# A change to a kernel

A Trainium2 kernel in raw Bass. Each change is traced through the code before it is run; then its result is given, and at the end why.

## The inputs

From the reference program:

~~~python
kernel_name = 'mk_flamingo_gated_d1_seqx_r4_0bcec6'
~~~

The reference program's inputs, by name, type and shape:

~~~text
x: float32 [2, 512, 1024]
ctx_4096: float32 [2, 1024, 1024]
g_xattn: float32 [1]
g_ffn: float32 [1]
L0_xattn_x1_scale: float32 [1]
L0_xattn_x1_zp: float32 [1]
L0_xattn_x2_scale: float32 [1]
L0_xattn_x2_zp: float32 [1]
L0_ffn_W_base: float32 [1024, 1024]
L0_ffn_b_base: float32 [1024]
L0_ffn_W_gate: float32 [8, 1024]
L0_ffn_W_thr: float32 [1024]
L0_ffn_b_thr: float32 [1]
L0_ffn_A_w: float32 [8, 16, 1024]
L0_ffn_B_w: float32 [8, 1024, 16]
~~~

## The kernel

This version passes the check below. Parts that the changes do not touch are left out, as marked.

~~~python
from contextlib import ExitStack
import concourse.bass as bass
from concourse import mybir
F32 = mybir.dt.float32
# ... lines 5 to 10 stand in the diff
AX = mybir.AxisListType
P = 128
CENTRE = 128.0
EPS = 1e-5
SCALING = 2.0
MAX_THRESHOLD = 0.125
def gated_block(nc, x, ctx_in, g_x, g_f, x1_scale, x1_zp, x2_scale, x2_zp,
                W_base, b_base, W_gate, W_thr, b_thr, A_w, B_w, out):
    B, S, D = x.shape
    O = W_base.shape[0]
    E, R, _ = A_w.shape
    assert E * R == P and O == D
    KT = D // P
    MT = S // P
    T = B * MT
    H = 512
    NH = D // H
    KH = KT // NH
    CPH = KT // 2
    CPB = NH * CPH
    G = P + E + 1
    GP = G + G % 2
    WC = GP + O
    NP = 3
    step = -(-WC // (2 * NP)) * 2
    piece = [(i * step, min((i + 1) * step, WC)) for i in range(NP)]
    outp = [(max(GP - a, 0), max(a - GP, 0), b - max(a, GP)) for a, b in piece]
    NS = 6
    NW = 2
    NU = 3
    A1_AFTER = 3
    WH = O // P // NH
# ... lines 43 to 50 stand in the diff
    flips += [("ln", 0, 0), ("ln", 0, 1)] + late[:3]
    for t in range(T):
        if t == A1_AFTER:
# ... lines 54 to 60 stand in the diff
            flips += late[12:]
    flip_no = {key: n for n, key in enumerate(flips)}
    flip_bank_of, before_in_bank, last_in_bank = {}, {}, {}
    n_alternate = 0
# ... lines 65 to 70 stand in the diff
            i = 6 + n_alternate % 2
            n_alternate += 1
        flip_bank_of[key] = i
        before_in_bank[key] = last_in_bank.get(i)
        last_in_bank[i] = key
    copies = [k for k in flips if k[0] == "q1"]
    col_sums = [k for k in flips if k[0] == "cols"]
    reads = [k for k in flips if k[0] not in ("q1", "cols")]
    split_keys = [k for k in reads if k[0] != "rows"]
    copy_no = {key: n for n, key in enumerate(copies)}
    read_no = {key: n for n, key in enumerate(reads)}
    split_no = {key: n for n, key in enumerate(split_keys)}
# ... lines 83 to 86 left out
    with es:
        def sb(name, shape, dt=F32):
            return es.enter_context(nc.sbuf_tensor(name, shape, dt))
        def sem(name):
            return es.enter_context(nc.semaphore(name))
        xs = sb("xs", [P, T, D])
        q2 = sb("q2", [P, KT, D], BF16)
        ring = sb("ring", [P, NS, 2 * H])
        work = sb("work", [P, NW, D])
# ... lines 96 to 111 left out
        prm = sb("prm", [P, 8])
        con = sb("con", [P, 16])
        st = sb("st", [P, T, 2, 6])
        mv = sb("mv", [P, 2, T, 2])
        cf = sb("cf", [P, 2, T, 5])
        rt = sb("rt", [P, T])
        gt = sb("gt", [P, 2, 64])
        with nc.sbuf_tensor("landing", [P, KT * WC + 2 * O + 4 * D], F32) as landing:
            pass
        WTl = sb("WTl", [P, KT, WC], F32R)
        BTh = sb("BTh", [P, O], F32R)
        BTl = sb("BTl", [P, O], F32R)
        lnTh = sb("lnTh", [P, 2, D], F32R)
        lnTl = sb("lnTl", [P, 2, D], F32R)
        after_WTl = KT * WC
        own_home = {("ctx", c): landing[:, c * WC + GP:c * WC + GP + 2 * H] for c in range(CPB)}
        own_home["W", OWN_W] = landing[:, after_WTl:after_WTl + D]
# ... lines 129 to 134 stand in the diff
        S1, Z1, S2, Z2, GX, GF, BT_ = [prm[:, i:i + 1] for i in range(7)]
        prow = rt[0:1, :]
        ones_row = gt[0:1, :, :].rearrange("p a b -> p (a b)")
        (R1, R2, TGX, TGF, SS, CA, D1, D1C, RROW, BROW, NBT, Z1D, D2,
         ) = [con[:, i:i + 1] for i in range(13)]
        s_scales = sem("s_scales")
        s_param = sem("s_param")
        s_recip = sem("s_recip")
        s_bias = sem("s_bias")
        ones_ready = sem("ones_ready")
        scales_spread = sem("scales_spread")
        scales_copied = sem("scales_copied")
        params_spread = sem("params_spread")
        s_prm = sem("s_prm")
        x_loaded = [sem(f"x_loaded{t}") for t in range(T)]
        own_loaded = {key: sem(f"own_loaded_{key[0]}{key[1]}") for key in own_home}
        slot_loaded = [sem(f"slot_loaded{s}") for s in range(NS)]
        s_ident = sem("s_ident")
# ... lines 153 to 161 left out
        q1_ready = sem("q1_ready")
        ctx_affine = sem("ctx_affine")
        q2_ready = sem("q2_ready")
        flipped = sem("flipped")
        flip_hi = sem("flip_hi")
        col_added = sem("col_added")
        flip_read = sem("flip_read")
        q1T_copied = sem("q1T_copied")
        q1_transposed = [sem(f"q1_transposed{m}") for m in range(MT)]
        prod_ready = sem("prod_ready")
        x1_part = sem("x1_part")
        cols_scaled = sem("cols_scaled")
# ... lines 174 to 179 stand in the diff
        hw_ready = sem("hw_ready")
        b_regrouped = sem("b_regrouped")
        base_part = sem("base_part")
        xb_ready = sem("xb_ready")
        out_part = sem("out_part")
        gates_loaded = sem("gates_loaded")
        s_stored = sem("s_stored")
        block = es.enter_context(nc.Block())
        def source(key):
            kind, n = key
            dst = home(key)
            if kind == "ctx":
                b, h, k2 = n // CPB, n % CPB // CPH, n % CPH
# ... lines 193 to 196 left out
            if kind == "W":
                return dst, W_base[n * P:(n + 1) * P, :]
            if kind == "B":
                return (dst.rearrange("p (e c) -> p e c", e=E),
                        B_w.rearrange("e (p j) r -> p e (j r)", p=P))
        @block.sync
        def _(sp):
            def load_x(t):
                b, m = t // MT, t % MT
                sp.dma_start(xs[:, t, :], x[b, m * P:(m + 1) * P, :]).then_inc(x_loaded[t], 16)
            def load_own(key):
                dst, src = source(key)
# ... lines 209 to 216 stand in the diff
                        sp.wait_ge(b_regrouped, 1)
                    else:
                        last = (old[0], old[1], 0 if old[0] == "gates" else 1)
                        sp.wait_ge(flipped, flip_no[last] + 1)
                s = slot_of[key]
                if key[0] == "gates":
                    sp.dma_start(ring[0:E, s, :], W_gate).then_inc(slot_loaded[s], 16)
                    sp.dma_start(ring[E:E + 1, s, :], W_thr.rearrange("(a d) -> a d", a=1)).then_inc(gates_loaded, 16)
# ... lines 225 to 230 stand in the diff
                if m == 0:
                    sp.wait_ge(prod_ready, NH * MT)
                sp.dma_start(q1T[:, :, m * P:(m + 1) * P], q1[:, t % 2, :], transpose=True).then_inc(q1_transposed[m], 16)
            for t in range(MT):
                load_x(t)
            for c in range(CPB):
                load_own(("ctx", c))
            for n in range(NS):
                load(n)
            for o in range(OWN_W, O // P):
                load_own(("W", o))
            load_x(MT)
            load_x(MT + 1)
            load(NS)
# ... lines 245 to 263 stand in the diff
                        sp.dma_start(out[b, m * P:(m + 1) * P, c:c + n], xs[:, t, c:c + n]).then_inc(s_stored, 16)
            sp.wait_ge(s_stored, 16 * (T - 1 + NP))
        def arrived(eng, key):
            if key in own_home:
                eng.wait_ge(own_loaded[key], 16)
                return
            eng.wait_ge(slot_loaded[slot_of[key]], 16 * turn_of[key])
        def split_views(key):
            kind, n, i = key
            src = bank[flip_bank_of[key]]
            if kind == "hw":
                return src[:, 0:P], hwTh[:, :], hwTl[:, :]
            if kind == "ln":
                j = n % 2
                cols = slice(i * H, (i + 1) * H)
                return src[:, :], lnTh[:, j, cols], lnTl[:, j, cols]
# ... lines 280 to 282 left out
            if kind == "gates":
                s = src[:, 0:KT * 16].rearrange("p (k c) -> p k c", k=KT)[:, :, 0:E + 1]
                return s, WTh[:, :, P:G], WTl[:, :, P:G]
            c0 = 0 if kind == "A" else GP + n * P
# ... lines 287 to 291 left out
        def _(pool):
            n_step = [0]
            def link(ins):
                n_step[0] += 1
                ins.then_inc(pool_step, 1)
                pool.wait_ge(pool_step, n_step[0])
            nc.gpsimd.memset(ones_row[:, :], 1.0).then_inc(ones_ready, 1)
# ... lines 299 to 301 left out
            nc.gpsimd.tensor_copy(idb[:, :], idf[:, :]).then_inc(s_ident, 1)
            nc.gpsimd.memset(ones_b[:, :], 1.0).then_inc(s_ident, 1)
            nc.gpsimd.memset(ones_h[:, :], 1.0).then_inc(s_ident, 1)
            link(nc.gpsimd.memset(mhalf[:, :], -0.5))
            if GP > G:
                nc.gpsimd.memset(WTh[:, :, G:GP].bitcast(F32), 0.0).then_inc(s_ident, 1)
                nc.gpsimd.memset(WTl[:, :, G:GP].bitcast(F32), 0.0).then_inc(s_ident, 1)
# ... lines 309 to 321 left out
            def sum_k(c):
                b, h, k2 = c // CPB, c % CPB // CPH, c % CPH
                pool.wait_ge(q2_ready, c + 1)
                tiles = [q2[:, 2 * k2 + i, h * H:(h + 1) * H] for i in range(2)]
                if k2 == 0:
                    nc.gpsimd.tensor_tensor(colacc[:, h, :], tiles[0], tiles[1], ALU.add).then_inc(col_added, 1)
                    n_add[0] += 1
                else:
                    for tile in tiles:
# ... lines 331 to 333 left out
            def add_columns(batch):
                pool.wait_ge(q1_affine, (batch + 1) * MT)
                for b, h, m in [c for c in col_adds if c[0] == batch]:
                    pool.wait_ge(cols_scaled, col_sums.index(("cols", b, h)) + 1)
# ... lines 338 to 351 left out
            ln_coefs(0, MT)
            ln_coefs(0, MT + 1)
            pool.wait_ge(bias_scaled, 1)
            for t in range(T):
                if t == A1_AFTER:
                    add_columns(1)
                    for m in range(MT + 1, T):
                        ln_coefs(1, m)
                add_bias(t)
                if t == 0:
                    ln_coefs(1, 3)
# ... lines 363 to 372 stand in the diff
            for i, p in enumerate((x1_scale, x1_zp, x2_scale, x2_zp)):
                act.dma_start(prow[:, i:i + 1], p.rearrange("(a d) -> a d", a=1)).then_inc(s_scales, 16)
            for i, p in enumerate((g_x, g_f, b_thr)):
                act.dma_start(prow[:, 4 + i:5 + i], p.rearrange("(a d) -> a d", a=1)).then_inc(s_param, 16)
            def affine_q1(t):
                if t >= 2:
                    act.wait_ge(q1_ready, t - 1)
                act.wait_ge(coefs[0], t + 1)
                nc.scalar.activation(q1u[:, t % 2, :], xs[:, t, :], ACT.Identity, bias=cf[:, 0, t, 4:5],
                                     scale=cf[:, 0, t, 3:4]).then_inc(q1_affine, 1)
            def affine_ctx(c):
                arrived(act, ("ctx", c))
                s = home(("ctx", c))
                if c >= NU:
                    act.wait_ge(q2_ready, c - NU + 1)
                nc.scalar.activation(q2u[:, c % NU, :], s, ACT.Identity, bias=Z2, scale=R2).then_inc(ctx_affine, 1)
            def add_row_term(t):
                if t % MT == 0:
                    act.wait_ge(flip_read, read_no["rows", t // MT] + 1)
                act.wait_ge(ln_ready, t + 1)
                nc.scalar.activation(xs[:, t, :], xs[:, t, :], ACT.Identity, bias=rt[:, t:t + 1],
                                     scale=1.0).then_inc(row_added, 1)
            def scale_columns(b, h):
                act.wait_ge(flipped, flip_no["cols", b, h] + 1)
                act.wait_ge(s_const, 1)
                nc.scalar.activation(colbc[:, h * H:(h + 1) * H], bank[flip_bank_of["cols", b, h]][:, :],
                                     ACT.Identity, scale=D1C).then_inc(cols_scaled, 1)
            def split_hi(key):
                act.wait_ge(flipped, flip_no[key] + 1)
                if key[0] == "ln" and key[1] >= 2:
                    act.wait_ge(base_part, NP * (key[1] - 1))
                if key[0] == "hw" and key[1]:
                    act.wait_ge(base_part, NP * key[1])
# ... lines 406 to 417 stand in the diff
                act.wait_ge(g_ready, t + 1)
                act.wait_ge(max_ready, t + 1)
                nc.scalar.activation(gt[:, j, 2:3], g[:, G - 1:G], ACT.Exp, bias=NBT, scale=-1.0).then_inc(exp_ready, 1)
                nc.scalar.activation(gt[:, j, 8:8 + E], g[:, P:P + E], ACT.Exp, bias=gt[:, j, 1:2],
                                     accum_out=gt[:, j, 4:5]).then_inc(exp_ready, 1)
# ... lines 423 to 428 stand in the diff
            affine_q1(2)
# ... lines 430 to 437 stand in the diff
            for c in range(3, CPB):
                affine_ctx(c)
            scale_columns(0, 0)
            scale_columns(0, 1)
            for key in early:
                split_hi(key)
            normalise(0)
# ... lines 445 to 450 stand in the diff
            nc.scalar.activation(tb[:, :], tb[:, :], ACT.Identity, scale=TGF).then_inc(bias_scaled, 1)
            for t in range(T):
                if t + 1 == MT:
                    normalise(MT)
                if t == 0:
                    arrived(act, ("B", 0))
                    act.wait_ge(cols_added, NH * MT - len(own_col_adds))
                    act.wait_ge(x1_part, NH * MT)
                    nc.scalar.activation(colbc[:, :].rearrange("p (j e r) -> p e j r", j=8, e=E),
                                         ring[:, slot_of["B", 0], :].rearrange("p (e j r) -> p e j r", e=E, j=8),
                                         ACT.Identity, scale=SCALING).then_inc(b_regrouped, 1)
                gate_exps(t)
                add_row_term(t)
# ... lines 464 to 491 stand in the diff
                    scale_columns(1, 1)
        @block.vector
        def _(dve):
            n_step = [0]
            def link(ins):
                n_step[0] += 1
                ins.then_inc(dve_step, 1)
                dve.wait_ge(dve_step, n_step[0])
            def step(ins):
                n_step[0] += 1
                ins.then_inc(dve_step, 1)
            def copy_q1T(t):
                m = t % MT
                dve.wait_ge(flipped, flip_no["q1", t] + 1)
                nc.vector.tensor_copy(q1T[:, :, m * P:(m + 1) * P],
                                      bank[flip_bank_of["q1", t]][:, :].bitcast(BF16).rearrange("p (k c) -> p k c", k=KT)
                                      ).then_inc(q1T_copied, 1)
            def half_stats(i, t, h):
                b, m = t // MT, t % MT
                if i == 0:
                    dve.wait_ge(x_loaded[t], 16)
                else:
                    dve.wait_ge(x1_part, (b * NH + h) * MT + m + 1)
                    if (b, h, m) not in own_col_adds:
                        dve.wait_ge(cols_added, col_adds.index((b, h, m)) + 1)
                nc.vector.bn_stats(st[:, t, h, :], xs[:, t, h * H:(h + 1) * H]).then_inc(dve_step, 1)
                n_step[0] += 1
            def ln_moments(i, t, halves=range(NH)):
                for h in halves:
                    half_stats(i, t, h)
                ln_inputs(i, t)
# ... lines 523 to 528 left out
            def round_q1(t):
                dve.wait_ge(q1_affine, t + 1)
                if t >= MT + 2:
                    dve.wait_ge(q1_transposed[t - 2 - MT], 16)
                elif t >= 2:
                    dve.wait_ge(flipped, flip_no["q1", t - 2] + 1)
                nc.vector.tensor_scalar(q1[:, t % 2, :], q1u[:, t % 2, :], -CENTRE, None, ALU.add).then_inc(q1_ready, 1)
            def round_ctx(c):
                b, h, k2 = c // CPB, c % CPB // CPH, c % CPH
                dve.wait_ge(ctx_affine, c + 1)
                q = q2[:, 2 * k2:2 * k2 + 2, h * H:(h + 1) * H]
                if b:
                    dve.wait_ge(prod_ready, NH * MT)
                nc.vector.tensor_scalar(q, q2u[:, c % NU, :].rearrange("p (k n) -> p k n", k=2),
                                        -CENTRE, None, ALU.add).then_inc(q2_ready, 1)
            def row_term(b):
                dve.wait_ge(flipped, flip_no["rows", b] + 1)
                nc.vector.tensor_scalar(rt[:, b * MT:(b + 1) * MT], bank[flip_bank_of["rows", b]][:, 0:MT], RROW, BROW,
                                        ALU.mult, ALU.add).then_inc(flip_read, 1)
            def add_product(b, h, m):
                n = (b * NH + h) * MT + m
                dve.wait_ge(prod_ready, n + 1)
                if h and (b, h, m) not in own_col_adds:
                    dve.wait_ge(cols_added, col_adds.index((b, h, m)) + 1)
                part = xs[:, b * MT + m, h * H:(h + 1) * H]
                nc.vector.scalar_tensor_tensor(out=part, in0=bank[prod_bank(h, m)][:, :], scalar=CA, in1=part,
                                               op0=ALU.mult, op1=ALU.add).then_inc(x1_part, 1)
            def add_column(b, h, m):
                dve.wait_ge(cols_scaled, col_sums.index(("cols", b, h)) + 1)
                if h == 0:
                    dve.wait_ge(x1_part, b * NH * MT + m + 1)
                part = xs[:, b * MT + m, h * H:(h + 1) * H]
                link(nc.vector.tensor_tensor(part, part, colbc[:, h * H:(h + 1) * H], ALU.add))
            def split_lo(key):
# ... lines 563 to 568 stand in the diff
                nc.vector.tensor_reduce(gt[:, j, 1:2], bank[3 * j][:, P:P + E], AX.X, ALU.max,
                                        negate=True).then_inc(max_ready, 1)
            def gate_weights(t):
                j = t % 2
                g = gt[:, j, :]
                dve.wait_ge(exp_ready, 2 * t + 1)
                link(nc.vector.tensor_scalar(g[:, 3:4], g[:, 2:3], 1.0, 1.0 / MAX_THRESHOLD, ALU.add, ALU.mult))
                dve.wait_ge(exp_ready, 2 * (t + 1))
                link(nc.vector.reciprocal(g[:, 5:7], g[:, 3:5]))
                link(nc.vector.scalar_tensor_tensor(out=g[:, 16:16 + E], in0=g[:, 8:8 + E], scalar=g[:, 6:7],
                                                    in1=g[:, 5:6].to_broadcast([P, E]),
                                                    op0=ALU.mult, op1=ALU.subtract))
# ... lines 581 to 584 left out
                if t:
                    dve.wait_ge(flipped, flip_no["hw", t - 1, 0] + 1)
                nc.vector.scalar_tensor_tensor(out=hw[:, :].rearrange("p (e r) -> p e r", e=E),
                                               in0=bank[3 * j][:, 0:P].rearrange("p (e r) -> p e r", e=E),
                                               scalar=g[:, 34:35],
                                               in1=g[:, 24:24 + E].unsqueeze(2).to_broadcast([P, E, R]),
                                               op0=ALU.mult, op1=ALU.mult).then_inc(hw_ready, 1)
            def finish(t):
                j = t % 2
                dve.wait_ge(xb_ready, t + 1)
                for i, (a, c, n) in enumerate(outp):
                    dve.wait_ge(base_part, NP * t + i + 1)
                    part = xs[:, t, c:c + n]
# ... lines 598 to 609 stand in the diff
            round_ctx(0)
            copy_q1T(1)
            round_q1(2)
            round_ctx(1)
            copy_q1T(2)
            round_q1(3)
            round_ctx(2)
            copy_q1T(3)
            link(nc.vector.tensor_scalar(D1, Z1, -1.0, CENTRE, ALU.mult, ALU.add))
            link(nc.vector.tensor_scalar(D2, Z2, -1.0, CENTRE, ALU.mult, ALU.add))
            link(nc.vector.tensor_tensor(SS, S1, S2, ALU.mult))
            dve.wait_ge(s_tanh, 2)
# ... lines 622 to 627 left out
            round_ctx(3)
            row_term(0)
            for c in range(4, CPB):
                round_ctx(c)
# ... lines 632 to 635 left out
            half_stats(1, 0, 0)
# ... lines 637 to 639 left out
            ln_moments(1, 0, (1,))
# ... lines 641 to 646 left out
            add_product(0, 1, 2)
            split_lo(("ln", 0, 0))
            split_lo(("ln", 0, 1))
            add_product(0, 1, 3)
            for key in late[:3]:
                split_lo(key)
            ln_moments(1, 1)
            for key in late[3:10]:
                split_lo(key)
            for t in range(T):
                gate_max(t)
                gate_weights(t)
# ... lines 659 to 668 stand in the diff
                        split_lo(key)
                    ln_moments(0, MT)
                    ln_moments(0, MT + 1)
                    ln_moments(1, 3)
                if t == A1_AFTER:
                    for m in range(1, MT):
                        ln_moments(1, MT + m)
# ... lines 676 to 695 stand in the diff
                    round_ctx(CPB + 7)
                    add_product(1, 0, 0)
                    add_product(1, 0, 1)
                    add_product(1, 0, 2)
                    add_product(1, 0, 3)
                    add_product(1, 1, 0)
                    add_product(1, 1, 1)
                    add_product(1, 1, 2)
                    ln_moments(1, MT)
                    add_product(1, 1, 3)
        @block.tensor
        def _(pe):
            mm = nc.tensor.matmul
            def flip_bank(key):
                old = before_in_bank[key]
                if old and old in copy_no:
                    pe.wait_ge(q1T_copied, copy_no[old] + 1)
                elif old in col_sums:
                    pe.wait_ge(cols_scaled, col_sums.index(old) + 1)
                elif old:
                    pe.wait_ge(flip_read, read_no[old] + 1)
                return bank[flip_bank_of[key]]
            def flip_q1(t):
                pe.wait_ge(q1_ready, t + 1)
                pb = flip_bank(("q1", t))[:, :].bitcast(BF16)
# ... lines 721 to 738 stand in the diff
            def product_chunk(k2, tiles):
                pe.wait_ge(q2_ready, k2 + 1)
                for m in tiles:
                    pe.wait_ge(q1T_copied, m + 1)
                    for k in (2 * k2, 2 * k2 + 1):
                        ins = product_step(0, m, k)
                    if k == KT - 1:
                        ins.then_inc(prod_ready, 1)
            def first_half(after_chunk):
                b = 1
                for k2 in range(CPH):
                    pe.wait_ge(q2_ready, b * NH * CPH + k2 + 1)
                    for m in range(MT):
                        if k2 == 0:
                            pe.wait_ge(q1_transposed[m], 16)
                        if k2 == 0 and m == 3:
                            pe.wait_ge(out_part, NP * (A1_AFTER - 1) + 1)
                        for k in (2 * k2, 2 * k2 + 1):
                            ins = product_step(0, m, k)
                        if k == KT - 1:
                            ins.then_inc(prod_ready, 1)
                    if k2 in after_chunk:
                        after_chunk[k2]()
            def second_half(b, after_tile):
                for k2 in range(CPH):
# ... lines 764 to 766 left out
                    for m in range(2):
                        for k in (2 * k2, 2 * k2 + 1):
                            ins = product_step(1, m, k)
                        if k == KT - 1:
                            ins.then_inc(prod_ready, 1)
                    if k2 == 2 and 0 in after_tile:
                        after_tile[0]()
                for m in range(1, MT):
                    if m >= 2:
                        pe.wait_ge(x1_part, b * NH * MT + m - 1)
                        for k in range(KT):
                            ins = product_step(1, m, k)
                        ins.then_inc(prod_ready, 1)
                    if m in after_tile:
                        after_tile[m]()
            def column_step(h, k2):
                pb = flip_bank(("cols", 0, h)) if k2 == 0 else bank[flip_bank_of["cols", 0, h]]
                pe.wait_ge(q2_ready, h * CPH + k2 + 1)
                for k in (2 * k2, 2 * k2 + 1):
                    ins = mm(pb[:, :], ones_b[:, :], q2[:, k, h * H:(h + 1) * H], start=(k == 0), stop=(k == KT - 1))
                if k2 == CPH - 1:
                    ins.then_inc(flipped, 1)
            def column_sums(h):
                pb = flip_bank(("cols", 1, h))
                pe.wait_ge(col_added, (h + 1) * (KT - 1))
                mm(pb[:, :], ones_h[:, :], colacc[:, h, :], start=True, stop=True).then_inc(flipped, 1)
            def flip_weight(key):
                if key[0] == "gates":
                    flip_gates()
                elif key[0] == "B":
# ... lines 797 to 799 left out
            def flip_weights(kind, n, i):
# ... lines 801 to 804 left out
                for k in range(KH):
                    ins = nc.tensor.transpose(pb[:, k * P:(k + 1) * P], s[:, (i * KH + k) * P:(i * KH + k + 1) * P],
                                              idf[:, :])
                ins.then_inc(flipped, 1)
            def flip_gates():
# ... lines 810 to 812 left out
                for k in range(KT):
                    ins = nc.tensor.transpose(pb[:, k * 16:k * 16 + E + 1],
                                              ring[0:E + 1, slot_of["gates", 0], k * P:(k + 1) * P],
                                              idf[0:E + 1, 0:E + 1])
                ins.then_inc(flipped, 1)
            def flip_B(i):
                pb = flip_bank(("B", 0, i))
                pe.wait_ge(b_regrouped, 1)
                for j in range(4):
                    ins = nc.tensor.transpose(pb[:, j * P:(j + 1) * P], colbc[:, (4 * i + j) * P:(4 * i + j + 1) * P],
                                              idf[:, :])
                ins.then_inc(flipped, 1)
            def flip_ln(t):
                pe.wait_ge(ln_ready, t + 1)
                s = work[:, t % NW, :]
                for i in range(NH):
                    pb = flip_bank(("ln", t, i))
                    for k in range(KH):
                        ins = nc.tensor.transpose(pb[:, k * P:(k + 1) * P],
                                                  s[:, (i * KH + k) * P:(i * KH + k + 1) * P], idf[:, :])
                    ins.then_inc(flipped, 1)
            def combined(t, i, weights=(), middle=None):
                j = t % 2
                a, b = piece[i]
                o = bank[3 * j + i][:, 0:b - a]
                weights = list(weights)
                for k in range(KT):
                    hi, lo = lnTh[:, j, k * P:(k + 1) * P], lnTl[:, j, k * P:(k + 1) * P]
                    mm(o, hi, WTh[:, k, a:b], start=(k == 0), stop=False, skip_group_check=True)
                    mm(o, hi, WTl[:, k, a:b], start=False, stop=False, skip_group_check=True)
                    ins = mm(o, lo, WTh[:, k, a:b], start=False, stop=(k == KT - 1), skip_group_check=True)
# ... lines 844 to 849 left out
                if i == 0:
                    ins.then_inc(g_ready, 1)
            def flip_hw(t):
                pe.wait_ge(hw_ready, t + 1)
                pb = flip_bank(("hw", t, 0))
                nc.tensor.transpose(pb[:, 0:P], hw[:, :], idf[:, :]).then_inc(flipped, 1)
            def moe(t, pieces):
                j = t % 2
                pe.wait_ge(flip_read, read_no[late[-1] if t == 0 else ("hw", t, 0)] + 1)
                hi, lo = hwTh[:, :], hwTl[:, :]
                for i in pieces:
                    a, c, n = outp[i]
                    o = bank[3 * j + i][:, a:a + n]
                    mm(o, hi, BTh[:, c:c + n], start=False, stop=False, skip_group_check=True)
                    mm(o, hi, BTl[:, c:c + n], start=False, stop=False, skip_group_check=True)
                    mm(o, lo, BTh[:, c:c + n], start=False, stop=True, skip_group_check=True).then_inc(base_part, 1)
            def keep_busy(n):
                for _ in range(n):
                    mm(bank[1][:, 0:P], idb[:, :], idb[:, :], start=True, stop=True)
            def flip_early(a, b):
                pe.wait_ge(x1_part, MT)
# ... lines 871 to 883 stand in the diff
            keep_busy(6)
# ... lines 885 to 898 stand in the diff
            flip_weight(late[0])
            pe.wait_ge(x1_part, NH * MT - 1)
            flip_weight(late[1])
            flip_weight(late[2])
            pe.wait_ge(flip_read, read_no[early[5]] + 1)
            for t in range(T):
                if t == A1_AFTER:
                    first_half({0: lambda: (row_sums(1), column_sums(0))})
                    pe.wait_ge(out_part, NP * t)
                    column_sums(1)
                    second_half(1, {})
                    pe.wait_ge(x1_part, 2 * NH * MT - 1)
                if t >= 2:
# ... lines 912 to 923 stand in the diff
                if t == A1_AFTER:
                    pe.wait_ge(x1_part, 2 * NH * MT)
                combined(t, 1)
                flip_hw(t)
                if t == 0:
                    pe.wait_ge(flip_read, read_no[late[11]] + 1)
                if t == 0:
                    combined(t, 2, late[12:])
                else:
                    combined(t, 2, middle=lambda: moe(t, (0, 1)))
                moe(t, (0, 1, 2) if t == 0 else (2,))
# ... lines 935 to 953 left out
~~~

## The check

Each version is built for the chip and then run in the instruction-level simulator with its race detector on. The run must end, and the outputs must be finite and agree with the reference within bounds. A version can fail by a data race, a semaphore race, a deadlock, NaN or inf, wrong values, a read of memory that it has not written, or a refusal by the build. The simulator fills memory that was never written with NaN and refuses most reads of bytes that still belong to an earlier tile.

## Change 1, to the kernel above

~~~diff
--- before.py
+++ after.py
@@ -5,6 +5,7 @@
 F32R = mybir.dt.float32r
 BF16 = mybir.dt.bfloat16
 FP16 = mybir.dt.float16
+U16 = mybir.dt.uint16
 U8 = mybir.dt.uint8
 ALU = mybir.AluOpType
 ACT = mybir.ActivationFunctionType
@@ -43,8 +44,11 @@
     OWN_W = 4
     chunks = [("A", 0), ("gates", 0)] + [("W", o) for o in range(OWN_W)] + [("B", 0)]
     chunks += [("ctx", c) for c in range(CPB, B * CPB)]
-    slot_of = {key: n % NS for n, key in enumerate(chunks)}
-    turn_of = {key: n // NS + 1 for n, key in enumerate(chunks)}
+    slots = list(range(NS)) + [0] + [(1, 2, 0)[n % 3] for n in range(CPB)]
+    slot_of = dict(zip(chunks, slots))
+    turn_of = {key: slots[:n + 1].count(slots[n]) for n, key in enumerate(chunks)}
+    older = {key: [c for c in chunks[:n] if slot_of[c] == slots[n]] for n, key in enumerate(chunks)}
+    by_dma = [t for t in range(T) if t % MT]
     early = [("A", 0, 0), ("A", 0, 1), ("gates", 0, 0)] + [("W", o, i) for o in range(2) for i in range(NH)]
     late = [("W", o, i) for o in range(2, O // P) for i in range(NH)] + [("B", 0, 0), ("B", 0, 1)]
     flips = [("q1", t) for t in range(MT)] + [("rows", 0), ("cols", 0, 0), ("cols", 0, 1)] + early
@@ -54,7 +58,7 @@
             flips += [("rows", 1), ("cols", 1, 0), ("cols", 1, 1)]
         if t == 0:
             flips += late[3:12]
-        if t + 1 < T:
+        if t + 1 == MT:
             flips += [("ln", t + 1, 0), ("ln", t + 1, 1)]
         flips += [("hw", t, 0)]
         if t == 0:
@@ -65,6 +69,8 @@
     for n, key in enumerate(flips):
         if key in early:
             i = (5, 0, 7, 6, 5, 0, 6)[early.index(key)]
+        elif key == ("rows", 0):
+            i = 2
         elif key in late:
             i = (5, 3, 7, 4, 5, 3, 4, 5, 3, 4, 5, 3, 4, 5)[late.index(key)]
         else:
@@ -129,6 +135,9 @@
         own_home["W", OWN_W + 1] = landing[:, after_WTl + O:after_WTl + O + D]
         own_home["W", OWN_W + 2] = landing[:, after_WTl + 2 * O + D:after_WTl + 2 * O + 2 * D]
         own_home["W", OWN_W + 3] = landing[:, after_WTl + 2 * O + 3 * D:after_WTl + 2 * O + 4 * D]
+        halves = ring[:, 3, :].bitcast(U16)
+        halvesT = ring[:, 4, :].bitcast(U16).rearrange("p (b t) -> p b t", t=P)
+        lnT = ring[:, 5, :]
         def home(key):
             return own_home[key] if key in own_home else ring[:, slot_of[key], :]
         bank = [es.enter_context(nc.psum_tensor(f"bank{i}", [P, H], F32)) for i in range(8)]
@@ -174,6 +183,11 @@
         cols_added = sem("cols_added")
         row_added = sem("row_added")
         ln_ready = sem("ln_ready")
+        ln_halved = sem("ln_halved")
+        ln_transposed = {t: sem(f"ln_transposed{t}") for t in by_dma}
+        ln_joined = sem("ln_joined")
+        ln_hi = sem("ln_hi")
+        ln_lo = sem("ln_lo")
         g_ready = sem("g_ready")
         max_ready = sem("max_ready")
         exp_ready = sem("exp_ready")
@@ -209,8 +223,8 @@
                 sp.dma_start(dst, src).then_inc(own_loaded[key], 16)
             def load(n):
                 key = chunks[n]
-                if n >= NS:
-                    old = chunks[n - NS]
+                if older[key]:
+                    old = older[key][-1]
                     if old[0] == "ctx":
                         sp.wait_ge(ctx_affine, old[1] + 1)
                     elif old[0] == "B":
@@ -225,6 +239,14 @@
                 else:
                     dst, src = source(key)
                     sp.dma_start(dst, src).then_inc(slot_loaded[s], 16)
+            def transpose_ln(t):
+                n = by_dma.index(t)
+                if n == 0:
+                    sp.wait_ge(flipped, flip_no["W", 2, 1] + 1)
+                sp.wait_ge(ln_halved, n + 1)
+                if n:
+                    sp.wait_ge(ln_joined, n)
+                sp.dma_start(halvesT, halves, transpose=True).then_inc(ln_transposed[t], 16)
             def transpose_q1(t):
                 m = t % MT
                 sp.wait_ge(q1_ready, t + 1)
@@ -245,19 +267,29 @@
             sp.dma_start(tb[:, :], b_base.rearrange("(a d) -> a d", a=1).to_broadcast([P, O])).then_inc(s_bias, 16)
             load_x(MT + 2)
             load_x(MT + 3)
-            for n in range(NS + 1, len(chunks)):
+            first_ctx = chunks.index(("ctx", CPB))
+            for n in range(first_ctx, first_ctx + 3):
+                load(n)
+            transpose_ln(1)
+            transpose_ln(2)
+            for n in range(first_ctx + 3, first_ctx + 6):
                 load(n)
             for t in range(T):
                 b, m = t // MT, t % MT
                 if t < T - 1:
                     sp.wait_ge(out_part, NP * (t + 1))
                     sp.dma_start(out[b, m * P:(m + 1) * P, :], xs[:, t, :]).then_inc(s_stored, 16)
-                    if t + 3 == A1_AFTER:
+                    if t == 0:
+                        transpose_ln(3)
                         transpose_q1(MT)
                         transpose_q1(MT + 1)
                         transpose_q1(MT + 2)
-                    if t + 2 == A1_AFTER:
+                    if t == 1:
+                        for n in range(first_ctx + 6, len(chunks)):
+                            load(n)
                         transpose_q1(MT + 3)
+                    if t + 3 in by_dma and t + 3 > MT:
+                        transpose_ln(t + 3)
                 else:
                     for i, (_, c, n) in enumerate(outp):
                         sp.wait_ge(out_part, NP * t + i + 1)
@@ -363,10 +395,10 @@
                     ln_coefs(0, MT + 2)
                 if t + 2 == A1_AFTER:
                     ln_coefs(0, MT + 3)
-                    for c in range(CPB, CPB + 2):
+                    for c in range(CPB, CPB + 4):
                         sum_k(c)
                 if t + 1 == A1_AFTER:
-                    for c in range(CPB + 2, 2 * CPB):
+                    for c in range(CPB + 4, 2 * CPB):
                         sum_k(c)
         @block.scalar
         def _(act):
@@ -406,12 +438,37 @@
                 src, hi, _ = split_views(key)
                 nc.scalar.copy(hi, src).then_inc(flip_hi, 1)
             def normalise(t):
-                if t >= NW:
+                if t - NW in by_dma:
+                    act.wait_ge(ln_halved, by_dma.index(t - NW) + 1)
+                elif t >= NW:
                     act.wait_ge(flipped, flip_no["ln", t - NW, 1] + 1)
                 w = work[:, t % NW, :]
                 act.wait_ge(coefs[1], t + 1)
                 nc.scalar.activation(w, xs[:, t, :], ACT.Identity, bias=cf[:, 1, t, 4:5],
                                      scale=cf[:, 1, t, 3:4]).then_inc(ln_ready, 1)
+            def halve(t):
+                n = by_dma.index(t)
+                if n == 0:
+                    act.wait_ge(flipped, flip_no["W", 1, 1] + 1)
+                else:
+                    act.wait_ge(ln_transposed[by_dma[n - 1]], 16)
+                act.wait_ge(ln_ready, t + 1)
+                nc.scalar.copy(halves.rearrange("p (h c) -> p h c", h=2),
+                               work[:, t % NW, :].bitcast(U16).rearrange("p (c h) -> p h c", h=2)).then_inc(ln_halved, 1)
+            def join(t):
+                n = by_dma.index(t)
+                if n == 0:
+                    act.wait_ge(flipped, flip_no["W", 3, 1] + 1)
+                else:
+                    act.wait_ge(ln_lo, n)
+                act.wait_ge(ln_transposed[t], 16)
+                nc.scalar.copy(lnT.bitcast(U16).rearrange("p (c h) -> p h c", h=2),
+                               halvesT.rearrange("p (h k) t -> p h (k t)", h=2)).then_inc(ln_joined, 1)
+            def joined_hi(t):
+                act.wait_ge(ln_joined, by_dma.index(t) + 1)
+                if t >= 2:
+                    act.wait_ge(base_part, NP * (t - 1))
+                nc.scalar.copy(lnTh[:, t % 2, :], lnT).then_inc(ln_hi, 1)
             def gate_exps(t):
                 j = t % 2
                 g = bank[3 * j]
@@ -423,6 +480,8 @@
             act.wait_ge(scales_spread, 1)
             nc.scalar.copy(prm[:, 0:4], bank[1][:, 256:260]).then_inc(scales_copied, 1)
             affine_q1(0)
+            act.wait_ge(params_spread, 1)
+            nc.scalar.copy(prm[:, 4:7], bank[2][:, 0:3]).then_inc(s_prm, 1)
             affine_q1(1)
             act.wait_ge(s_recip, 2)
             affine_ctx(0)
@@ -430,8 +489,6 @@
             affine_ctx(1)
             affine_q1(3)
             affine_ctx(2)
-            act.wait_ge(params_spread, 1)
-            nc.scalar.copy(prm[:, 4:7], bank[2][:, 0:3]).then_inc(s_prm, 1)
             act.wait_ge(s_prm, 1)
             nc.scalar.activation(TGX, GX, ACT.Tanh).then_inc(s_tanh, 1)
             nc.scalar.activation(TGF, GF, ACT.Tanh).then_inc(s_tanh, 1)
@@ -445,6 +502,7 @@
             for key in [("ln", 0, 0), ("ln", 0, 1)] + late[:7]:
                 split_hi(key)
             normalise(1)
+            halve(1)
             for key in late[7:10]:
                 split_hi(key)
             act.wait_ge(s_bias, 16)
@@ -464,28 +522,34 @@
                 if t == 0:
                     for key in late[10:12]:
                         split_hi(key)
-                if t + 1 < T:
+                if t + 1 in by_dma:
+                    join(t + 1)
+                elif t + 1 < T:
                     split_hi(("ln", t + 1, 0))
                     split_hi(("ln", t + 1, 1))
+                if t + 1 == A1_AFTER:
+                    affine_ctx(CPB + 5)
                 split_hi(("hw", t, 0))
+                if t + 1 in by_dma:
+                    joined_hi(t + 1)
                 if t == 0:
                     for key in late[12:]:
                         split_hi(key)
-                if t + 2 < T and t + 2 != MT:
+                if t + 2 in by_dma:
                     normalise(t + 2)
+                    halve(t + 2)
                 if t + 3 == A1_AFTER:
-                    affine_q1(MT)
-                    affine_q1(MT + 1)
                     affine_ctx(CPB)
                     affine_ctx(CPB + 1)
                     affine_ctx(CPB + 2)
+                    affine_q1(MT)
+                    affine_q1(MT + 1)
                 if t + 2 == A1_AFTER:
                     affine_q1(MT + 2)
                     affine_q1(MT + 3)
                     affine_ctx(CPB + 3)
                     affine_ctx(CPB + 4)
                 if t + 1 == A1_AFTER:
-                    affine_ctx(CPB + 5)
                     affine_ctx(CPB + 6)
                     affine_ctx(CPB + 7)
                     scale_columns(1, 0)
@@ -563,6 +627,10 @@
                 dve.wait_ge(flip_hi, split_no[key] + 1)
                 src, hi, lo = split_views(key)
                 nc.vector.tensor_tensor(lo, src, hi.bitcast(F32), ALU.subtract).then_inc(flip_read, 1)
+            def joined_lo(t):
+                dve.wait_ge(ln_hi, by_dma.index(t) + 1)
+                nc.vector.tensor_tensor(lnTl[:, t % 2, :], lnT, lnTh[:, t % 2, :].bitcast(F32),
+                                        ALU.subtract).then_inc(ln_lo, 1)
             def gate_max(t):
                 j = t % 2
                 dve.wait_ge(g_ready, t + 1)
@@ -598,12 +666,14 @@
                     nc.vector.scalar_tensor_tensor(out=part, in0=bank[3 * j + i][:, a:a + n], scalar=TGF, in1=part,
                                                    op0=ALU.mult, op1=ALU.add).then_inc(out_part, 1)
             ln_moments(0, 0)
-            ln_moments(0, 1)
+            half_stats(0, 1, 0)
             dve.wait_ge(scales_copied, 1)
             nc.vector.reciprocal(R1, S1).then_inc(s_recip, 1)
             nc.vector.reciprocal(R2, S2).then_inc(s_recip, 1)
-            ln_moments(0, 2)
+            ln_moments(0, 1, (1,))
+            half_stats(0, 2, 0)
             round_q1(0)
+            ln_moments(0, 2, (1,))
             ln_moments(0, 3)
             round_q1(1)
             copy_q1T(0)
@@ -659,10 +729,12 @@
                 if t == 0:
                     for key in late[10:12]:
                         split_lo(key)
-                if t + 1 < T:
+                if t + 1 == MT:
                     split_lo(("ln", t + 1, 0))
                     split_lo(("ln", t + 1, 1))
                 split_lo(("hw", t, 0))
+                if t + 1 in by_dma:
+                    joined_lo(t + 1)
                 if t == 0:
                     ln_moments(1, 2)
                     for key in late[12:]:
@@ -676,20 +748,20 @@
                 if t == 0:
                     ln_moments(0, MT + 2)
                 if t + 2 == A1_AFTER:
+                    round_ctx(CPB)
+                    round_ctx(CPB + 1)
+                    round_ctx(CPB + 2)
                     ln_moments(0, MT + 3)
                     round_q1(MT)
                     round_q1(MT + 1)
-                    round_ctx(CPB)
-                    round_ctx(CPB + 1)
-                    round_ctx(CPB + 2)
                 if t + 1 == A1_AFTER:
                     round_q1(MT + 3)
-                    round_ctx(CPB + 3)
-                    round_ctx(CPB + 4)
                     round_ctx(CPB + 5)
                 finish(t)
                 if t + 2 == A1_AFTER:
                     round_q1(MT + 2)
+                    round_ctx(CPB + 3)
+                    round_ctx(CPB + 4)
                 if t + 1 == A1_AFTER:
                     round_ctx(CPB + 6)
                     row_term(1)
@@ -721,18 +793,18 @@
                 for k in range(KT):
                     ins = nc.tensor.transpose(pb[:, k * P:(k + 1) * P], q1[:, t % 2, k * P:(k + 1) * P], idb[:, :])
                 ins.then_inc(flipped, 1)
-            def row_sums(b):
-                if b == 0:
-                    pe.wait_ge(q1T_copied, MT)
-                else:
-                    for done in q1_transposed:
-                        pe.wait_ge(done, 16)
+            def row_sums(b, tiles=range(MT)):
                 pb = flip_bank(("rows", b))
-                for m in range(MT):
+                for m in tiles:
+                    if b == 0:
+                        pe.wait_ge(q1T_copied, m + 1)
+                    else:
+                        pe.wait_ge(q1_transposed[m], 16)
                     for k in range(KT):
                         ins = mm(pb[:, m:m + 1], q1T[:, k, m * P:(m + 1) * P], ones_b[:, 0:1],
                                  start=(k == 0), stop=(k == KT - 1))
-                ins.then_inc(flipped, 1)
+                if tiles[-1] == MT - 1:
+                    ins.then_inc(flipped, 1)
             def product_step(h, m, k):
                 return mm(bank[prod_bank(h, m)][:, :], q1T[:, k, m * P:(m + 1) * P],
                           q2[:, k, h * H:(h + 1) * H], start=(k == 0), stop=(k == KT - 1))
@@ -871,13 +943,15 @@
                 for key in early[a:b]:
                     flip_weight(key)
             pe.wait_ge(ones_ready, 1)
+            pe.wait_ge(s_ident, 3 + 2 * (GP > G))
+            keep_busy(20)
             pe.wait_ge(s_scales, 4 * 16)
             mm(bank[1][:, 256:260], ones_row[:, :], prow[:, 0:4], start=True, stop=True).then_inc(scales_spread, 1)
+            keep_busy(12)
             pe.wait_ge(s_param, 3 * 16)
             mm(bank[2][:, 0:3], ones_row[:, :], prow[:, 4:7], start=True, stop=True).then_inc(params_spread, 1)
-            pe.wait_ge(s_ident, 3 + 2 * (GP > G))
             pe.wait_ge(coefs[0], 1)
-            keep_busy(32)
+            keep_busy(16)
             flip_q1(0)
             keep_busy(6)
             flip_q1(1)
@@ -885,14 +959,19 @@
             product_chunk(0, (0, 1))
             flip_q1(2)
             product_chunk(1, (0, 1))
+            row_sums(0, (0, 1))
             flip_q1(3)
-            product_chunk(0, (2, 3))
-            row_sums(0)
-            product_chunk(1, (2, 3))
+            product_chunk(0, (2,))
+            product_chunk(1, (2,))
+            row_sums(0, (2,))
+            product_chunk(0, (3,))
+            product_chunk(1, (3,))
+            row_sums(0, (3,))
             for k2 in range(CPH):
                 column_step(0, k2)
                 if k2 >= 2:
                     product_chunk(k2, range(MT))
+            pe.wait_ge(flip_read, read_no["rows", 0] + 1)
             second_half(0, {1: lambda: flip_early(0, 4),
                             2: lambda: flip_early(4, 7)})
             flip_ln(0)
@@ -912,12 +991,15 @@
                     pe.wait_ge(out_part, NP * (t - 1))
                 if t == 1:
                     pe.wait_ge(flip_read, read_no[late[-1]] + 1)
-                pe.wait_ge(flip_read, read_no["ln", t, 1] + 1)
+                if t in by_dma:
+                    pe.wait_ge(ln_lo, by_dma.index(t) + 1)
+                else:
+                    pe.wait_ge(flip_read, read_no["ln", t, 1] + 1)
                 combined(t, 0, late[3:10] if t == 0 else ())
                 if t == 0:
                     for key in late[10:12]:
                         flip_weight(key)
-                if t + 1 < T:
+                if t + 1 == MT:
                     flip_ln(t + 1)
                 if t == 0:
                     pe.wait_ge(flip_read, read_no[late[5]] + 1)
~~~

### Trace

1. Hunks in order.
- U16 dtype.
- `slots`, `slot_of`, `turn_of`, `older`, `by_dma` replace modulo ring slots.
- `("ln", t + 1, ...)` flips stay only for `t + 1 == MT`; ("rows", 0) goes to bank 2.
- `halves`, `halvesT`, `lnT` alias ring slots 3, 4, 5.
- New semaphores: ln_halved, ln_transposed{t}, ln_joined, ln_hi, ln_lo.
- SP: `load` uses `older`; new `transpose_ln`; loads and transposes reordered.
- Pool: sum_k split 4/4.
- ACT: normalise waits, `halve`, `join`, `joined_hi`; the prm[:, 4:7] copy moves before affine_q1(1); affine order.
- DVE: `joined_lo`; stats and rounding reordered.
- PE: row_sums by tiles; `keep_busy(20)`, `keep_busy(12)`, `keep_busy(16)` around the spreads in banks 1 and 2; interleaved products; wait for rows 0 before second_half; combined waits ln_lo.

2. Slots. The printed loops fit MT=4, T=8, KT=8, CPB=8. Chunks: A0→0, gates→1, W0..W3→2..5, B→0, ctx8..15→1,2,0,1,2,0,1,2. Slots 3, 4, 5 receive one load each. ctx8 follows gates, ctx9 follows W0, ctx10 follows B (`b_regrouped`), ctx11 follows ctx8. `turn_of[ctx15]` counts slot 2 as W0, ctx9, ctx12, ctx15 = 4, so the wait is 64. Each `load` waits on the immediately older user of its slot.

3. Layout. `halves[t, h*1024+c]` holds half h of element c. The transpose gives `halvesT[p, h*8+k, t]` = half h of work[t, k*128+p]. `join` interleaves it to lnT[p, k*128+t], the layout that flip_ln gave. A u16 passes exactly through ScalarE's fp32. The transpose is 2-byte, to SBUF, from SP only, so only one transpose stream exists. The Trainium skill names bf16 and fp16 for 2-byte transposes and does not discuss uint16 separately, which leaves a small doubt.

4. Is ring reuse ordered? halve(1) waits flipped of W1.1 (slot 3). transpose_ln(1) waits W2.1 (slot 4). join(1) waits W3.1 (slot 5). Later trips wait ln_transposed of the previous tile, `ln_joined, n` and `ln_lo, n`. For t=2: halve waits ln_transposed[1], transpose waits ln_halved≥2 and ln_joined≥1, join waits ln_lo≥1. For t=7 (n=5): ln_transposed[6], ln_halved≥6, ln_joined≥5, ln_lo≥5. All closed.

5. The removed wait on the ln flip also protected the landing: lnTh[:,1] is W6's home and lnTl[:,1] is W7's. ACT runs split_hi of late[10:12] (W7) before join(1), and that waits flipped past W6 and W7. DVE's joined_lo(1) waits ln_hi, which follows. For t≥2 `base_part, NP * (t - 1)` covers tile t-2's readers: t=3 waits for 6, which is moe(1) complete.

6. Does SP deadlock? The ctx10 load waits b_regrouped, which ACT issues after halve(1) and before join(1), so transpose_ln(1) can be issued in time. transpose_ln(2) waits ln_halved 2 at the end of ACT's t=0, and join(1) lies earlier. ctx11..13 wait for ctx8..10's affine, next on ACT. transpose_ln(3) waits ln_halved 3 at the end of ACT's t=1 work on tile 3; that halve needs ln_transposed[2], already issued. transpose_q1(4) follows, and round_q1(6) comes after finish(1) on DVE, so no cycle forms. transpose_ln(5) is in SP t=2, halve(5) in ACT t=3, join(5) in ACT t=4; the last, transpose_ln(7), is in SP t=4 with halve(7) in ACT t=5.

7. q2u turns: affine_ctx(11) waits q2_ready≥9 and affine_ctx(12) waits ≥10; DVE rounds ctx8..10 at t=1 before finish. affine_ctx(13) waits ≥11. affine_q1(6) waits q1_ready≥5, from round_q1(4) at t=1. Pool's sum_k(11) waits q2_ready≥12, rounded after finish(1); add_bias(1) precedes it on Pool. No cycle.

8. Rows 0 in bank 2: has ACT finished reading bank[2][:, 0:3]? row_sums(0,(0,1)) waits q1T_copied≥1. copy_q1T(0) follows round_q1(1) on DVE, which waits q1_affine≥2, from affine_q1(1), which ACT runs after the prm copy on a strict FIFO. Ordered. The later `pe.wait_ge(flip_read, read_no["rows", 0] + 1)` guards bank 2 before second_half. The body of prod_bank is left out; nothing is concluded from it. The next alternates become cols(0,0)→6 and cols(0,1)→7, and flip_bank derives their waits from before_in_bank.

9. Start-up on PE, bank 1. The new order is `mm(bank[1][:, 256:260], ...).then_inc(scales_spread, 1)`, then `keep_busy(12)`, and only then `pe.wait_ge(s_param, 3 * 16)`. `keep_busy` does `mm(bank[1][:, 0:P], idb, idb, start=True, stop=True)`: bank 1 on all four quadrants. ACT does `act.wait_ge(scales_spread, 1)` and then `nc.scalar.copy(prm[:, 0:4], bank[1][:, 256:260])`.

Does anything hold the twelve matmuls until that copy ends? Its completion is signalled by scales_copied, and PE has no wait on it between the spread and keep_busy(12). The preceding waits (ones_ready, s_ident, s_scales) all precede the spread. Nothing orders them.

Previously the 32 fillers stood after `pe.wait_ge(coefs[0], 1)`, whose producer's lines are left out; in that version no filler matmul directly followed the spread.

10. Do disjoint columns excuse it? Columns 0:128 and 256:260 are different bytes. The Trainium skill's PSUM page says two engines in the same bank and quadrant at once collide, TensorE write against ScalarE read included, even at disjoint columns, and asks for a semaphore guard by bank. Twelve cold 128-column matmuls last about 12 × 107 ns ≈ 1.3 µs, beginning as the copy is released, so overlap is practically certain. keep_busy(20), before the spread, has no reader beside it. keep_busy(16) stands after coefs[0]. The fault is confined to keep_busy(12).

11. Weighing. The transposed path, ring reuse and start order close. The unordered pair is PE's bank 1 writes against ACT's read of the scales in bank 1, met within the first microseconds on any schedule. The expected failure is a PSUM bank conflict; the residual doubt is whether the detector compares banks or only bytes.

Verdict before the run: it fails with a data race (chance of passing: 33 in 100).

### Result

The version failed with a data race.

~~~text
PsumBankConflict: PSUM bank conflict (core 0): Activation READ(bank1) and the earlier PE WRITE(bank1) both use PSUM bank 1, partitions 0-31, and nothing orders them: the earlier instruction is PE instruction #33 and engine Activation is only synchronized with PE instructions through #21.
Prior Instruction I-1249 :  PE Matmult out=[dt.float32@bank1_set:[[512, 128], [1, 128]]] in=[dt.bfloat16@idb_set:[[128, 128], [1, 128]], dt.bfloat16@idb_set:[[128, 128], [1, 128]]] start_tensor_calc=True stop_tensor_calc=True tile_size=(128, 128) tile_position=(0, 0) 
Current Instruction I-341 : ACT TensorCopy wait:S[scales_spread]>=1 out=[dt.float32@prm_set:[[8, 128], [1, 4]]] in=[dt.float32@bank1_set+256:[[512, 128], [1, 4]]]  update:S[scales_copied]++1
~~~

## Trying a fix

Step 9 found it. The conflict is ACT's scales copy (I-341, `bank1_set+256`) against PE #33; PE #21 fits the spread after `keep_busy(20)`, and #22 to #33 fit `keep_busy(12)`. PE needs a wait on `scales_copied` before those twelve.

~~~diff
--- before.py
+++ after.py
@@ -948,4 +948,5 @@
             pe.wait_ge(s_scales, 4 * 16)
             mm(bank[1][:, 256:260], ones_row[:, :], prow[:, 0:4], start=True, stop=True).then_inc(scales_spread, 1)
+            pe.wait_ge(scales_copied, 1)
             keep_busy(12)
             pe.wait_ge(s_param, 3 * 16)
~~~

The copy increments `scales_copied` on completion, so all twelve bank 1 writes come after its read. ACT's copy needs only `scales_spread`, already issued by PE, so no cycle forms. `keep_busy(16)` also falls behind this wait, and the `params_spread` reader is in bank 2, ordered before `row_sums` as step 8 shows. The remaining risk is a later fault in the transposed ln path, which the early stop hid, for instance the uint16 transpose. Chance of passing: 77 in 100.

The patched version passed the check.

The pass confirms that the wait on `scales_copied` cures this conflict and closes no cycle in the simulator; the patched version was not run on a chip. It gives up the overlap of the twelve fillers with ACT's scales copy. Another way would be to give these twelve fillers alone bank 2, whose first printed read, ACT's copy to `prm[:, 4:7]`, waits for the parameter spread that follows them. That is untried, and `keep_busy(16)` could not move with them unguarded, since it follows that spread. No run tested the change's other hunks alone.

## Why change 1 failed

The bytes are disjoint, but the bank decides. The Trainium skill's PSUM page gives the rule: a TensorE write and a ScalarE read of one bank and quadrant at once collide even at disjoint columns. Before the change the fillers stood after `pe.wait_ge(coefs[0], 1)`; that wait likely protected the copy, though its producer is left out.

On a chip, that page reports an error status and wrong read data when such accesses overlap.

The trace in hindsight. The forecast before the run was right. Step 9 decided it, with step 10 supplying the bank rule; both hold. Step 10's "practically certain" is an estimate that no run timed. Its claim that the fault is confined to `keep_busy(12)` rests, for `keep_busy(16)`, on the left-out producer of `coefs[0]`; the patched version puts `keep_busy(16)` behind the wait on `scales_copied` in any case. The result settles step 11's doubt: the detector compares banks. The pass of the patched version answers, for the simulator only, step 3's doubt about the uint16 transpose.

To carry over. When filler matmuls are moved next to a small PSUM result, check that no other engine can still be reading or writing the bank and quadrants that they write; disjoint columns do not help, and the reader's wait on the result does not hold back PE's next matmuls.
